# A change to a kernel

A Trainium2 kernel in raw Bass. Each change is traced through the code before it is run; then its result is given, and at the end why.

## The inputs

The reference program's inputs, by name, type and shape:

~~~text
x: float32 [1250, 1024]
src: int32 [21250]
dst: int32 [21250]
edge_weight: float32 [21250]
L0_gnn_bias: float32 [1024]
L1_gnn_rms_w: float32 [1024]
L1_gnn_W_down: float32 [1024, 256]
L1_gnn_Wl: float32 [256, 256]
L1_gnn_Wr: float32 [256, 256]
L1_gnn_att: float32 [4, 64]
L1_gnn_W_up: float32 [256, 1024]
L2_gnn_W: float32 [1024, 1024]
L2_gnn_b: float32 [1024]
L3_gnn_W_self0: float32 [1024, 1024]
L3_gnn_W_neigh0: float32 [1024, 1024]
L3_gnn_b0: float32 [1024]
L3_gnn_W_self1: float32 [1024, 1024]
L3_gnn_W_neigh1: float32 [1024, 1024]
L3_gnn_b1: float32 [1024]
~~~

## The kernel

This version passes the check below. Parts that the changes do not touch are left out, as marked.

~~~python
from contextlib import ExitStack
import concourse.bass as bass
from concourse import mybir
DT = mybir.dt
F32, F32R, I32 = DT.float32, DT.float32r, DT.int32
ALU = mybir.AluOpType
ACT = mybir.ActivationFunctionType
AX = mybir.AxisListType
P = 128
NODES, EDGES = 1250, 21250
FEAT, HID, HEADS = 1024, 256, 4
HEAD_DIM = HID // HEADS
BLOCKS = -(-NODES // P)
ROWS = BLOCKS * P
KB = FEAT // P
HALF = 512
PART = P // 2
QUAD = HALF // P
PAIR = 2 * P
SUB = 55
SUBS = -(-NODES // SUB)
SUB_TILES = 8
WINDOW = SUB_TILES * P
GROUP = 32
ROW_GROUPS = 6
FINE = 8
ROW_FINES = GROUP // FINE * ROW_GROUPS
ROW_EDGES = GROUP * ROW_GROUPS
ROUNDS = -(-P * ROW_EDGES // WINDOW)
EDGES_HELD = (ROUNDS + 1) * WINDOW + P * ROW_EDGES
CELL = 11
CELL_VIEW = 2 * P
CELL_COLS = CELL * BLOCKS
BATCH = 4
BATCHES = -(-NODES // (CELL * BATCH))
CELLS = BATCH * BATCHES
# ... lines 37 to 42 stand in the diff
FAR_EDGE = 32768.0
NO_NODE = 4 * ROWS
EPS = 1e-5
RMS_EPS = 1e-6
SLOPE = 0.2
BOUND = 40.0
BIG_ROOT = 2.0 ** 50
class Memory:
    def __init__(self, nc, ctx, stage):
        self.nc, self.ctx, self.stage, self.named, self.gathered = nc, ctx, stage, [], []
    def sb(self, name, shape, dtype=F32, side=None):
        return self.ctx.enter_context(self.nc.sbuf_tensor(f"{self.stage}_{name}", shape, dtype, side=side))
    def ps(self, name, shape):
        return self.ctx.enter_context(self.nc.psum_tensor(f"{self.stage}_{name}", shape, F32))
    def sem(self, name):
        self.named.append(self.ctx.enter_context(self.nc.semaphore(f"{self.stage}_{name}")))
        return self.named[-1]
    def sems(self, name, n=2):
        return [self.sem(f"{name}{i}") for i in range(n)]
    def block(self, gpsimd_works=False):
        self.ctx.callback(self.clear)
        return self.ctx.enter_context(self.nc.Block(no_gpsimd_drain=not gpsimd_works))
    def clear(self):
        numbers = sorted(sem.num for sem in self.named)
        ends = [n for n in numbers if n + 1 not in numbers]
        if self.gathered:
            low = min(sem.num for sem in self.gathered)
            self.nc.gpsimd.dma_reset(range(low, low + len(self.gathered)))
        for first, last in zip([n for n in numbers if n - 1 not in numbers], ends):
            self.nc.gpsimd.sem_clear(range(first, last + 1))
        self.nc.all_engine_barrier(sem_only=True)
def find_ranges(nc, dve, nodes, hit, spans, starts, count, groups):
    wide = [P, count, groups]
    nc.vector.tensor_tensor(hit[:, 0], nodes[:, 1, :].unsqueeze(2).to_broadcast(wide),
                            spans[:, 0, :].unsqueeze(1).to_broadcast(wide), ALU.is_ge)
    nc.vector.tensor_tensor(hit[:, 1], nodes[:, 0, :].unsqueeze(2).to_broadcast(wide),
                            spans[:, 1, :].unsqueeze(1).to_broadcast(wide), ALU.is_le)
    dve.drain()
    nc.vector.tensor_tensor(hit[:, 0], hit[:, 0], hit[:, 1], ALU.mult)
    dve.drain()
    nc.vector.tensor_tensor(hit[:, 1], hit[:, 0], starts[:, 1, :].unsqueeze(1).to_broadcast(wide), ALU.mult)
    nc.vector.tensor_tensor(hit[:, 0], hit[:, 0], starts[:, 0, :].unsqueeze(1).to_broadcast(wide), ALU.mult)
    dve.drain()
def setup(nc, io, g, edge_fields):
    with ExitStack() as ctx:
        m = Memory(nc, ctx, "setup")
        iota_i = m.sb("iota_i", [P, ROWS], I32)
        row_i = m.sb("row_i", [P, 1], I32)
        cell_i = m.sb("cell_i", [P, CELLS], I32)
        start_i = m.sb("start_i", [P, ROW_GROUPS], I32)
        row = g["row"]
        dst_held = m.sb("dst_held", [P, ROW_GROUPS, GROUP], I32)
        spans = m.sb("spans", [P, 2, ROW_GROUPS])
        starts = m.sb("starts", [P, 2, ROW_GROUPS])
        cell_nodes = m.sb("cell_nodes", [P, 2, CELLS])
        cell_hit = m.sb("cell_hit", [P, 2, CELLS, ROW_GROUPS])
        found = [m.sb(f"found{n}", [P, P]) for n in range(2)]
        most = [m.sb(f"most{n}", [P, 1]) for n in range(2)]
        cell_first = m.sb("cell_first", [P, 1])
        cell_span = m.sb("cell_span", [P, 1])
        rounds = m.sb("rounds", [1, 1])
        found_t = [m.ps(f"found_t{n}", [P, P]) for n in range(2)]
        most_t = m.ps("most_t", [1, P])
        ranges_loaded, made, ident_step, ident_made, iota_made = (
            m.sem(n) for n in "ranges_loaded made ident_step ident_made iota_made".split())
        found_ready, found_turned, most_ready, most_turned = (
            m.sem(n) for n in "found_ready found_turned most_ready most_turned".split())
        one_ready, row_made = m.sem("one_ready"), m.sem("row_made")
        block = m.block(gpsimd_works=True)
        @block.sync
        def _(sp):
            sp.dma_start(dst_held[:, :, :].rearrange("p g n -> p (g n)"), io["dst_by_row"])\
                .then_inc(ranges_loaded, 16)
        @block.gpsimd
        def _(pool):
            pool.iota(cell_i[:, :], pattern=[[CELL, CELLS]], base=0, channel_multiplier=0).then_inc(made, 1)
            pool.iota(start_i[:, :], pattern=[[GROUP, ROW_GROUPS]], base=0, channel_multiplier=ROW_EDGES)\
                .then_inc(made, 1)
            pool.iota(row_i[:, :], pattern=[[0, 1]], base=0, channel_multiplier=1).then_inc(made, 1)
# ... lines 122 to 126 left out
            for b in range(CLEARED_BY_POOL):
                pool.iota(g["weights_held"][0:CELL_COLS, b, :].bitcast(I32), pattern=[[0, BATCH * P]], base=0,
                          channel_multiplier=0)
            pool.wait_ge(row_made, 1)
            gather_fields(nc, g, edge_fields, g["fields_landed"])
        @block.scalar
        def _(act):
            act.wait_ge(one_ready, 1)
            for part in range(2):
                nc.scalar.activation(g["counts_t"][:, part * BLOCKS // 2:(part + 1) * BLOCKS // 2, :],
                                     g["one"][:, :].unsqueeze(2).to_broadcast([P, BLOCKS // 2, ROWS]), ACT.Copy,
                                     scale=0.0)
            nc.scalar.activation(g["weights_held"][0:CELL_COLS, CLEARED_BY_POOL:, :],
                                 g["one"][0:CELL_COLS, :].unsqueeze(2)
                                 .to_broadcast([CELL_COLS, WEIGHT_BATCHES - CLEARED_BY_POOL, BATCH * P]), ACT.Copy,
                                 scale=0.0)
        @block.vector
        def _(dve):
            nc.vector.memset(g["one"][:, :], 1.0).then_inc(one_ready, 1)
            nc.vector.memset(g["eps"][:, :], EPS)
            nc.vector.memset(g["rms_eps"][:, :], RMS_EPS)
            for n in range(2):
                nc.vector.memset(found[n][:, :], 0.0)
            dve.wait_ge(made, 3)
            nc.vector.tensor_copy(cell_nodes[:, 0, :], cell_i[:, :])
            nc.vector.tensor_copy(starts[:, 0, :], start_i[:, :])
            nc.vector.tensor_copy(row[:, :], row_i[:, :])
            dve.drain()
            nc.vector.tensor_scalar(cell_nodes[:, 1, :], cell_nodes[:, 0, :], float(CELL - 1), None, ALU.add)
            nc.vector.tensor_scalar(starts[:, 1, :], starts[:, 0, :], float(GROUP), None, ALU.add)
            nc.vector.tensor_scalar(g["cell_base"][:, :], row[:, :], float(CELL), None, ALU.mult)
            dve.drain()
            nc.vector.tensor_scalar(starts[:, 0, :], starts[:, 0, :], -1.0, FAR_EDGE, ALU.mult, ALU.add)
            dve.wait_ge(ranges_loaded, 16)
            nc.vector.tensor_reduce(spans[:, 0, :], dst_held[:, :, :], AX.X, ALU.min)
            nc.vector.tensor_reduce(spans[:, 1, :], dst_held[:, :, :], AX.X, ALU.max)
            dve.drain()
            find_ranges(nc, dve, cell_nodes, cell_hit, spans, starts, CELLS, ROW_GROUPS)
            for n in range(2):
                nc.vector.tensor_reduce(found[n][:, 0:CELLS], cell_hit[:, n], AX.X, ALU.max).then_inc(found_ready, 1)
            dve.wait_ge(iota_made, 1)
            nc.vector.tensor_copy(g["iota"][:, :], iota_i[:, :])
            dve.wait_ge(found_turned, 2)
            for n in range(2):
                nc.vector.tensor_reduce(most[n][:, :], found_t[n][:, :], AX.X, ALU.max)
            dve.drain()
            nc.vector.tensor_scalar(cell_first[:, :], most[0][:, :], -1.0, FAR_EDGE, ALU.mult, ALU.add)
            dve.drain()
            nc.vector.tensor_scalar(cell_first[:, :], cell_first[:, :], float(P * ROW_EDGES - GROUP), None, ALU.min)
            dve.drain()
            nc.vector.tensor_scalar(g["cell_row"][:, :], cell_first[:, :], 1.0 / GROUP, None, ALU.mult)\
                .then_inc(row_made, 1)
            nc.vector.tensor_tensor(cell_span[:, :], most[1][:, :], cell_first[:, :], ALU.subtract)\
                .then_inc(most_ready, 1)
            nc.vector.tensor_scalar(g["pick"][:, :, :],
                                    g["iota"][:, 0:QUADS * HEADS].unsqueeze(2).to_broadcast([P, QUADS * HEADS, PART]),
                                    row[:, :], None, ALU.is_equal)
            dve.wait_ge(most_turned, 1)
            nc.vector.tensor_reduce(rounds[:, :], most_t[:, :], AX.X, ALU.max)
            dve.drain()
            nc.vector.tensor_scalar(rounds[:, :], rounds[:, :], 1.0 / CELL_VIEW, 0.5 - 0.5 / CELL_VIEW, ALU.mult, ALU.add)
            dve.drain()
            nc.vector.tensor_scalar(rounds[:, :], rounds[:, :], 1.0, None, ALU.max)
            dve.drain()
            nc.vector.tensor_copy(g["rounds"][:, 0:1], rounds[:, :])
        @block.tensor
        def _(pe):
            pe.wait_ge(ident_made, 1)
            for n in range(2):
                pe.wait_ge(found_ready, n + 1)
                nc.tensor.transpose(found_t[n][:, :], found[n][:, :], g["ident"][:, :]).then_inc(found_turned, 1)
            pe.wait_ge(most_ready, 1)
            nc.tensor.matmul(most_t[:, :], cell_span[:, :], g["ident"][:, :], start=True, stop=True)\
                .then_inc(most_turned, 1)
def gather_fields(nc, g, edge_fields, landed):
    nc.gpsimd.indirect_dma_start(g["fields"][:, :, :].rearrange("g e f -> g (e f)"), None,
                                 edge_fields.rearrange("(r n) f -> r (n f)", n=GROUP),
                                 bass.IndirectOffsetOnAxis(g["cell_row"][0:CELLS, :], 0)).then_inc(landed, 16)
def load_table(nc, g, function):
# ... lines 206 to 214 stand in the diff
        m = Memory(nc, ctx, "build")
        fields = g["fields"]
        key, part, weight = (fields[:, :, n].bitcast(F32) for n in range(FIELDS))
        src_high = m.sb("src_high", [CELLS, CELL_VIEW], I32)
        edge_key = m.sb("edge_key", [P, CELLS, 2])
        edge_src = m.sb("edge_src", [P, CELLS, 2])
        edge_weight = m.sb("edge_weight", [P, CELLS, 2])
        key_hot = [m.sb(f"key_hot{s}", [P, 2 * BATCH, CELL_COLS], F32R) for s in range(2)]
        src_hot = [m.sb(f"src_hot{s}", [P, 2 * BATCH, P], F32R) for s in range(2)]
        src_weight = [m.sb(f"src_weight{s}", [P, 2 * BATCH, P]) for s in range(2)]
        ones = m.sb("ones", [P, P], F32R)
        unread = m.sb("unread", [P, 2, P])
        count_ps = [m.ps(f"count_ps{s}", [P, BATCH * CELL_COLS]) for s in range(2)]
        weight_ps = [m.ps(f"weight_ps{s}", [CELL_COLS, BATCH * P]) for s in range(2)]
        turn_ps = [m.ps(f"turn_ps{s}", [P, HALF]) for s in range(2)]
        degree_ps = m.ps("degree_ps", [P, 2, PAIR])
        next_landed, row_moved = m.sem("next_landed"), m.sem("row_moved")
        m.gathered = [next_landed]
        key_made, part_made, fields_turned, weight_turned, weight_kept = (
            m.sem(n) for n in "key_made part_made fields_turned weight_turned weight_kept".split())
        src_ready, key_ready, weighted_ready, counted, cells_done, added, weight_out = (
            m.sem(n) for n in "src_ready key_ready weighted_ready counted cells_done added weight_out".split())
        degrees_summed, degrees_taken, rooted, weight_stored, counts_stored = (
            m.sem(n) for n in "degrees_summed degrees_taken rooted weight_stored counts_stored".split())
        raw_ready = m.sems("raw_ready", KB)
        first_ready = m.sem("first_ready")
        block = m.block(gpsimd_works=True)
        @block.gpsimd
        def _(pool):
            nc.gpsimd.tensor_scalar(g["cell_row"][:, :], g["cell_row"][:, :], CELL_VIEW // GROUP, None, ALU.add)\
                .then_inc(row_moved, 1)
            pool.wait_ge(row_moved, 1)
            pool.wait_ge(fields_turned, 4)
            pool.wait_ge(weight_turned, 2)
            gather_fields(nc, g, edge_fields, next_landed)
            pool.wait_ge(next_landed, 16)
        @block.sync
        def _(sp):
            def load_weights(k):
# ... lines 254 to 274 stand in the diff
            sp.wait_ge(counts_stored, 16 * BLOCKS)
        @block.vector
        def _(dve):
            nc.vector.memset(ones[:, :].bitcast(F32), 1.0)
            dve.wait_ge(g["fields_landed"], 16)
            nc.vector.tensor_scalar(src_high[:, :], fields[:, :, 1], 7, None, ALU.logical_shift_right)
            nc.vector.tensor_scalar(key, fields[:, :, 0], g["cell_base"][0:CELLS, :], float(BLOCKS),
                                    ALU.subtract, ALU.mult)
            dve.drain()
            nc.vector.tensor_scalar(fields[:, :, 1], fields[:, :, 1], P - 1, None, ALU.bitwise_and)
            nc.vector.tensor_tensor(key, key, src_high[:, :], ALU.add).then_inc(key_made, 1)
            dve.drain()
            nc.vector.tensor_copy(part, fields[:, :, 1]).then_inc(part_made, 1)
            dve.wait_ge(fields_turned, 4)
            for n, held in enumerate((edge_key, edge_src)):
                nc.vector.tensor_copy(held[:, :, :].rearrange("p g t -> p t g"),
# ... lines 291 to 321 stand in the diff
                for j in range(2):
                    nc.vector.tensor_tensor_reduce(unread[:, j, :], degree_ps[:, pair % 2, j * P:(j + 1) * P],
                                                   g["ident"][:, :], 1.0, 0.0, ALU.mult, ALU.add,
                                                   g["degree"][:, 2 * pair + j:2 * pair + j + 1])\
                        .then_inc(degrees_taken, 1)
            mark_sources(0)
            for b in range(BATCHES):
# ... lines 329 to 335 stand in the diff
                for pair in range(BLOCKS // 2):
                    if pair_at[pair] + COUNT_LAG + 2 == b:
                        take_degrees(pair)
            for b in range(BATCHES - COUNT_LAG, BATCHES):
                add_counts(b)
            for pair in range(BLOCKS // 2):
                if pair_at[pair] + COUNT_LAG + 2 >= BATCHES:
                    take_degrees(pair)
            dve.drain()
            dve.sem_inc(rooted, 1)
            nc.vector.tensor_scalar(g["inverse"][:, :], g["degree"][:, :], 1.0, None, ALU.max)
            dve.drain()
            nc.vector.reciprocal(g["inverse"][:, :], g["inverse"][:, :])
            dve.wait_ge(rooted, 2)
            nc.vector.reciprocal(g["root"][:, :], g["root"][:, :])
        @block.scalar
        def _(act):
            load_table(nc, g, ACT.Copy)
            act.wait_ge(weight_turned, 2)
            nc.scalar.activation(edge_weight[:, :, :].rearrange("p g t -> p t g"),
# ... lines 356 to 366 stand in the diff
                last.then_inc(weighted_ready, 1)
# ... lines 368 to 378 stand in the diff
                .then_inc(rooted, 1)
        @block.tensor
        def _(pe):
            for n, (held, made) in enumerate(((key, key_made), (part, part_made))):
                pe.wait_ge(made, 1)
                for t in range(2):
                    nc.tensor.transpose(turn_ps[0][:, (2 * n + t) * CELLS:(2 * n + t + 1) * CELLS],
                                        held[:, t * P:(t + 1) * P], g["ident"][0:CELLS, 0:CELLS])\
                        .then_inc(fields_turned, 1)
            pe.wait_ge(g["fields_landed"], 16)
# ... lines 389 to 400 stand in the diff
                                                src_hot[s][:, 2 * c + t, :], key_hot[s][:, 2 * c + t, :],
# ... lines 402 to 410 stand in the diff
                                                    key_hot[s][:, 2 * c + t, :].bitcast(F32),
# ... lines 412 to 423 stand in the diff
                                            start=(a == 0), stop=(a == BLOCKS - 1))
                last.then_inc(degrees_summed, 1)
            pe.wait_ge(weight_kept, 1)
            for b in range(BATCHES + 1):
                if b < BATCHES:
                    add_cells(b)
                for pair in range(BLOCKS // 2):
                    if pair_at[pair] + COUNT_LAG + 1 == b:
                        add_degrees(pair)
            for pair in range(BLOCKS // 2):
                if pair_at[pair] + COUNT_LAG + 1 > BATCHES:
                    add_degrees(pair)
def gather_half(nc, got, src, a, xl_d, landed):
    for t in range(QUAD):
        nc.gpsimd.indirect_dma_start(got[:, t, :], None, xl_d,
                                     bass.IndirectOffsetOnAxis(src[:, a * QUAD + t:a * QUAD + t + 1], 0))\
            .then_inc(landed, 16)
def picked(g, first, end):
    return g["pick"][:, first:end, :].rearrange("p x n -> p (x n)")
def rows(dram, tile):
    return dram[bass.ds(tile * P, P), :]
class WeightSplit:
    def __init__(self, m, name, dram, width, blocks=KB, scale=None):
        self.dram, self.width, self.blocks, self.scale = dram, width, blocks, scale
        self.slots = blocks
        self.hi = m.sb(f"{name}_hi", [P, blocks, width], F32R)
        self.lo = m.sb(f"{name}_lo", [P, blocks, width], F32R)
        self.raw = m.sb(f"{name}_raw", [P, self.slots, width])
        self.raw_ready = m.sems(f"{name}_raw_ready", self.slots)
        self.raw_free = m.sem(f"{name}_raw_free")
        self.hi_ready = m.sem(f"{name}_hi_ready")
    def load(self, sp):
        for k in range(self.blocks):
            if k >= self.slots:
                sp.wait_ge(self.raw_free, k - self.slots + 1)
            sp.dma_start(self.raw[:, k % self.slots, :], self.dram[k * P:(k + 1) * P, :])\
                .then_inc(self.raw_ready[k % self.slots], 16)
    def high(self, act, nc, blocks=None):
        for k in blocks or range(self.blocks):
            act.wait_ge(self.raw_ready[k % self.slots], 16 * (k // self.slots + 1))
            scale = 1.0 if self.scale is None else self.scale[:, k:k + 1]
            nc.scalar.activation(self.hi[:, k, :], self.raw[:, k % self.slots, :], ACT.Copy, scale=scale)\
                .then_inc(self.hi_ready, 1)
    def low(self, dve, nc):
        for k in range(self.blocks):
            dve.wait_ge(self.hi_ready, k + 1)
            scale = 1.0 if self.scale is None else self.scale[:, k:k + 1]
            nc.vector.scalar_tensor_tensor(out=self.lo[:, k, :], in0=self.raw[:, k % self.slots, :], scalar=scale,
                                           in1=self.hi[:, k, :].bitcast(F32), op0=ALU.mult,
                                           op1=ALU.subtract).then_inc(self.raw_free, 1)
    def wait(self, pe, k):
        pe.wait_ge(self.raw_free, k + 1)
def product(nc, out, hi, lo, split, width=FEAT):
    step = min(width, HALF)
    for k in range(split.blocks):
        split.wait(nc.tensor, k)
        for t, (x, w) in enumerate(((hi, split.hi), (hi, split.lo), (lo, split.hi))):
            for a in range(0, width, step):
                last = nc.tensor.matmul(out[:, a:a + step], x[:, k, :], w[:, k, a:a + step],
                                        start=(k == 0 and t == 0),
                                        stop=(k == split.blocks - 1 and t == 2))
    return last
class Norm:
    def __init__(self, m):
        self.stats = m.sb("ln_stats", [P, 2, 6])
        self.mean_var = m.sb("ln_mean_var", [P, 2])
        self.rstd = m.sb("ln_rstd", [P, 1])
        self.var_ready, self.std_ready = m.sem("ln_var_ready"), m.sem("ln_std_ready")
    def root(self, act, nc, g, n):
        act.wait_ge(self.var_ready, n)
        nc.scalar.activation(self.rstd[:, :], self.mean_var[:, 1:2], ACT.Sqrt, bias=g["eps"][:, :])\
            .then_inc(self.std_ready, 1)
    def program(self, dve, nc, out, x, n):
        for h in range(2):
            nc.vector.bn_stats(self.stats[:, h, :], x[:, h * HALF:(h + 1) * HALF])
        dve.drain()
        nc.vector.bn_aggr(self.mean_var[:, :], self.stats[:, :, :]).then_inc(self.var_ready, 1)
        dve.wait_ge(self.std_ready, n)
        nc.vector.reciprocal(self.rstd[:, :], self.rstd[:, :])
# ... lines 503 to 505 left out
def front_stage(nc, g, io, w_hi, w_lo, xt_first, x1_d, xl_d, xr_d, loop_d, best, summed, first_src, first_got,
# ... lines 507 to 509 left out
    with ExitStack() as ctx:
# ... lines 511 to 570 left out
        def own_scores(engine, first, end, nodes=PART):
# ... lines 572 to 671 left out
        def _(pe):
            def multiply(tile, half):
                u = tile % 2
                passes = [(part, k) for part in range(3) for k in range(KB)]
                for n in range(half * len(passes) // 2, (half + 1) * len(passes) // 2):
# ... lines 677 to 684 left out
                    held, weight = ((xt_hi, w_hi), (xt_lo, w_hi), (xt_hi, w_lo))[part]
                    for a in range(0, FEAT, HALF):
                        last = nc.tensor.matmul(y_ps[:, a:a + HALF], held[u][:, k, :], weight[:, k, a:a + HALF],
# ... lines 688 to 698 left out
            def multiply_turned(tile):
                pe.wait_ge(s["yt_lo_ready"], tile + 1)
                pe.wait_ge(s["down_ready"], tile)
                product(nc, down_ps, yt_hi, yt_lo, w, width=HID).then_inc(s["down_whole"], 1)
# ... lines 703 to 709 left out
            def multiply_down(tile):
# ... lines 711 to 716 left out
                product(nc, xl_ps, dt_hi, dt_lo, left, width=HID)
                product(nc, xr_ps, dt_hi, dt_lo, right, width=HID).then_inc(s["xl_whole"], 1)
# ... lines 719 to 808 left out
        def _(dve):
# ... lines 810 to 816 left out
            def add_bias(tile):
                u = tile % 2
                dve.wait_ge(x_ready[u], 16 * (tile // 2 + 1))
                nc.vector.tensor_tensor(x[:, u, :], x[:, u, :], bias[:, :], ALU.add).then_inc(s["bias_added"], 1)
            def finish(tile):
# ... lines 822 to 828 left out
                nc.vector.tensor_tensor(y[:, u, :], y_ps[:, :], x[:, u, :], ALU.add).then_inc(s["y_ps_free"], 1)
# ... lines 830 to 851 left out
            def take_heads(tile):
# ... lines 853 to 857 left out
                nc.vector.tensor_tensor(loop_sum[:, :], xr_ps[:, :], xl[:, u, :], ALU.add)\
# ... lines 859 to 865 left out
                nc.vector.tensor_reduce(loop_score[:, u, :].rearrange("p (t k) -> p k t", t=2),
                                        loop_sum[:, :].rearrange("p (k t d) -> p k t d", k=KH, t=2),
                                        AX.X, ALU.add).then_inc(s["xr_whole"], 1)
            def begin_ranges():
# ... lines 870 to 877 left out
                nc.vector.tensor_scalar(sub_nodes[:, 1, :], sub_nodes[:, 0, :], float(SUB - 1), None, ALU.add)
                nc.vector.tensor_scalar(starts[:, 1, :], starts[:, 0, :], float(FINE), None, ALU.add)
                dve.drain()
                nc.vector.tensor_scalar(starts[:, 0, :], starts[:, 0, :], -1.0, FAR_EDGE, ALU.mult, ALU.add)
                dve.drain()
            def number_nodes():
# ... lines 884 to 886 left out
                nc.vector.tensor_copy(g["node"][:, :], node_i[:, :])
# ... lines 888 to 891 left out
                nc.vector.tensor_scalar(g["node"][:, :], g["node"][:, :], lower[:, :], 1.0, ALU.add, ALU.add)
                nc.vector.tensor_scalar(held_row[:, 0:1], row[:, :], lower[:, :], None, ALU.add)
# ... lines 894 to 896 left out
                nc.vector.tensor_scalar(g["node"][:, :], g["node"][:, :], held_row[:, 1:2], -1.0, ALU.mult, ALU.add)
                dve.drain()
                nc.vector.tensor_scalar(g["far_node"][:, :], g["node"][:, :], -BIG_ROOT, None, ALU.mult)
# ... lines 900 to 903 left out
            def limit_edges():
                dve.wait_ge(s["most_turned"], 1)
                nc.vector.tensor_scalar(edge_limits[:, 0:SUBS], most_t[:, 0:SUBS], -1.0, FAR_EDGE, ALU.mult, ALU.add)\
# ... lines 907 to 919 left out
                nc.vector.tensor_scalar(rounds[:, :], rounds[:, :], 1.0 / WINDOW, 0.5 - 0.5 / WINDOW, ALU.mult, ALU.add)
# ... lines 921 to 970 left out
def attention_stage(nc, g, src_d, dst_d, xl_d, xr_d, best, summed, x1_d, mixed_d, fetched, first_src, first_got,
# ... lines 972 to 979 left out
    with nc.Fori(0, rounds) as again, ExitStack() as ctx:
        m = Memory(nc, ctx, "attention")
        def slots(name, shape, dtype=F32, n=2):
# ... lines 983 to 1000 left out
        hot = slots("hot", [P, SUB_TILES + 1, SUB])
# ... lines 1002 to 1004 left out
        nothing = m.sb("nothing", [ROWS - SUB * SUBS, HEAD_DIM])
# ... lines 1006 to 1010 left out
        src_ready, dst_ready, xr_ready, raw_ready = (
# ... lines 1012 to 1033 left out
        def held(j, a):
# ... lines 1035 to 1046 left out
        def _(sp):
            def load(j):
# ... lines 1049 to 1053 left out
                if j >= 1:
                    sp.dma_start(src[j % 3][:, :], src_d[window].rearrange("(p t) -> p t", p=P))\
                        .then_inc(src_ready[j % 3], 16)
# ... lines 1057 to 1068 left out
                held = min(PART, 32 * ((ROWS - j * SUB) // 32))
                for part in range(2):
                    sp.dma_start(xr[j % 3][part * PART:part * PART + held, :].bitcast(F32),
                                 xr_d[part][j * SUB:j * SUB + held, :]).then_inc(xr_ready[j % 3], 16)
# ... lines 1073 to 1085 left out
            def load_ahead():
                for t, tile in enumerate(fetched.x):
# ... lines 1088 to 1090 left out
                for t, tile in enumerate(fetched.mixed):
# ... lines 1092 to 1103 left out
            for j in range(3, SUBS):
# ... lines 1105 to 1107 left out
                for k, visit in enumerate(FETCH_VISITS):
# ... lines 1109 to 1123 left out
        def _(pool):
            for j in range(SUBS):
                s = j % 3
                if j >= 1:
                    pool.wait_ge(src_ready[s], 16 * (j // 3 + (1 if s else 0)))
                for a in range(QUADS):
# ... lines 1130 to 1132 left out
                    if n >= 1:
                        gather_half(nc, held(j, a), src[s], a, xl_d, got_ready[n % GOT])
# ... lines 1135 to 1139 left out
        def _(pe):
            def messages(i):
# ... lines 1142 to 1151 left out
                for t in range(QUAD):
                    nc.tensor.matmul(message_ps[b][:, t * P:(t + 1) * P], held(j, a)[:, t, k * P:(k + 1) * P],
# ... lines 1154 to 1188 left out
            def mix(j, tiles):
                for t in tiles:
                    if t % QUAD == 0:
                        pe.wait_ge(weighed, QUADS * j + t // QUAD + 1)
                    last = nc.tensor.matmul(mix_ps[j % 2][0:2 * SUB, 0:HEADS * (HEAD_DIM + 1)],
                                            hot[j % 2][:, t:t + 2, :].rearrange("p t n -> p (t n)"),
# ... lines 1195 to 1205 left out
            def multiply_ahead(k):
                if k == 0:
                    pe.wait_ge(ahead_low, 1)
                for p, (turned_rows, w) in enumerate(((ahead_hi, fetched.up_hi), (ahead_hi, fetched.up_lo),
# ... lines 1210 to 1248 left out
        def _(act):
# ... lines 1250 to 1288 left out
            for i in range(LAST + 2 * UNITS):
# ... lines 1290 to 1296 left out
                if q == 0 and j in SPLIT_VISITS:
                    high(SPLIT_VISITS.index(j))
# ... lines 1299 to 1311 left out
        def _(dve):
# ... lines 1313 to 1341 left out
            def find_edges(j):
                dve.wait_ge(dst_ready[j % 4], 16 * (j // 4 + 1))
                shape = [P, SUB_TILES, SUB]
                nc.vector.tensor_tensor(hot[j % 2][:, 0:SUB_TILES, :], g["iota"][:, j * SUB:(j + 1) * SUB].unsqueeze(1)
# ... lines 1346 to 1351 left out
            def weigh(j, half):
# ... lines 1353 to 1355 left out
                nc.vector.tensor_tensor(weighted[b][:, tiles, :, 0:HEAD_DIM].rearrange("p t h d -> p (t h) d"),
                                        held(j, half)[:, :, :].rearrange("p t (h d) -> p (t h) d", h=HEADS),
# ... lines 1358 to 1360 left out
            def finish(j):
# ... lines 1362 to 1369 left out
                nc.vector.tensor_tensor(whole, mix_ps[b][0:SUB, 0:HEADS * (HEAD_DIM + 1)]
                                        .rearrange("p (h d) -> p h d", h=HEADS), whole, ALU.add).then_inc(summed_up, 1)
                dve.wait_ge(summed_up, j + 1)
                nc.vector.tensor_scalar(inverse[:, :], whole[:, :, HEAD_DIM], 1e-16, None, ALU.add).then_inc(guarded, 1)
# ... lines 1374 to 1386 left out
            def finish_ahead():
                dve.wait_ge(ahead_loaded, AHEAD_LOADS)
                dve.wait_ge(up_ahead, 1)
                for a in range(2):
                    half = first_x[:, a * HALF:(a + 1) * HALF]
                    nc.vector.tensor_tensor(half, message_ps[a][:, :], half, ALU.add)
# ... lines 1393 to 1406 left out
            for s in range(2):
                nc.vector.memset(hot[s][:, SUB_TILES, :], 0.0)
# ... lines 1409 to 1412 left out
            for i in range(LAST + 3 * UNITS):
# ... lines 1414 to 1431 left out
                if q == 3 and j in SPLIT_VISITS:
                    low(SPLIT_VISITS.index(j))
# ... lines 1434 to 1455 left out
def layers_stage(nc, g, io, mixed_d, x1_d, x2_d, x3_d, self_d, hidden_d, out_d, fetched):
# ... lines 1457 to 1472 left out
    def output(phase, t):
        return list(STORED).index(phase) * BLOCKS + t
    def turn_number(phase, t):
        return (0 if phase == GCN else 1 + TURNED.index(phase)) * BLOCKS + t
    def sum_number(phase, t):
        return SUMS.index(phase) * BLOCKS + t
    def raw_number(phase, k):
        return KB - SPLIT + list(WEIGHTS).index(phase) * KB + k if phase in WEIGHTS else k - SPLIT
    with ExitStack() as ctx:
# ... lines 1482 to 1525 left out
        def _(sp):
# ... lines 1527 to 1552 left out
            def load_bias(phase):
                before = SIDE_LOADS.index((phase, 0))
# ... lines 1555 to 1557 left out
            def load_rest(phase, t):
                before = REST_LOADS.index((phase, t))
# ... lines 1560 to 1566 left out
            def load_self(phase, t):
                stored(sp, SELF if phase == HIDDEN_SUM else SELF_NEXT, t)
                if t % 2:
                    sp.wait_ge(rest_free, REST_LOADS.index((phase, t)))
                    sp.dma_start(rest[:, :], rows(self_d, t)).then_inc(rest_ready, 16)
                else:
                    sp.wait_ge(side_free, SIDE_LOADS.index((phase, t)))
# ... lines 1574 to 1646 left out
        def _(pe):
# ... lines 1648 to 1658 left out
            def multiply_up(t):
# ... lines 1660 to 1662 left out
                for k in range(KH):
                    for p, (rows_in, w) in enumerate(((mixed_hi, fetched.up_hi), (mixed_hi, fetched.up_lo),
# ... lines 1665 to 1685 left out
            def multiply(phase, t, blocks):
# ... lines 1687 to 1692 left out
                for k in blocks:
                    if t == 0 and (phase != GCN or k >= SPLIT):
                        pe.wait_ge(w_low_ready, raw_number(phase, k) + 1)
                    for p, (rows_in, w) in enumerate(((hi, w_hi), (hi, w_lo), (lo, w_hi))):
# ... lines 1697 to 1770 left out
        def _(act):
            load_table(nc, g, ACT.Sqrt)
            def weight_high(phase, k):
# ... lines 1774 to 1778 left out
                elif phase != GCN and k < KB - 1:
                    act.wait_ge(w_free, TURNED.index(phase - 1) * (KB - 1) + k + 1)
# ... lines 1781 to 1789 left out
            def take_turned(phase, t):
# ... lines 1791 to 1793 left out
                if phase in TURNED and t == 0:
                    act.wait_ge(parts_free, TURNED.index(phase) + 1)
# ... lines 1796 to 1819 left out
            for phase in range(1, PHASES):
                for t in range(BLOCKS):
                    if phase in SUMS and t == LAST and phase + 1 in TURNED:
                        take_turned(phase + 1, 0)
                    if phase in NORMED:
                        norm.root(act, nc, g, NORMED.index(phase) * BLOCKS + t + 1)
# ... lines 1826 to 1835 left out
        def _(dve):
# ... lines 1837 to 1849 left out
            def take_dense(phase, t):
                n = unit(phase, t)
                dve.wait_ge(dense_high, (DENSE.index(phase) // 2) * BLOCKS + t + 1)
# ... lines 1853 to 1855 left out
            def add_loops(t):
                dve.wait_ge(counts_ready[t % 2], 16 * (t // 2 + 1))
                nc.vector.tensor_tensor(counts[t % 2][:, t, :], counts[t % 2][:, t, :].bitcast(F32), g["ident"][:, :],
                                        ALU.add).then_inc(loop_added, 1)
# ... lines 1860 to 1866 left out
            def normalise(phase, t, out):
                norm.program(dve, nc, out, out, NORMED.index(phase) * BLOCKS + t + 1).then_inc(y_ready, 1)
            def finish_up(t):
# ... lines 1870 to 1873 left out
                nc.vector.tensor_tensor(out, up_ps[:, :], up_tile(t), ALU.add).then_inc(up_free, 1)
                dve.drain()
                normalise(GCN, t, out)
            def finish_gcn(t):
                n = unit(GCN_SUM, t)
                out = output_slot(GCN_SUM, t)
                dve.wait_ge(side_ready, 16 * (SIDE_LOADS.index((GCN_SUM, 0)) + 1))
                dve.wait_ge(rest_ready, 16 * (REST_LOADS.index((GCN_SUM, t)) + 1))
                dve.wait_ge(multiplied, n + 1)
                nc.vector.scalar_tensor_tensor(out=out, in0=y_ps[n % 2][:, :], scalar=g["root"][:, t:t + 1],
                                               in1=side[:, :], op0=ALU.mult, op1=ALU.add).then_inc(y_ps_free, 1)
# ... lines 1885 to 1887 left out
                nc.vector.scalar_tensor_tensor(out=out, in0=out, scalar=0.0, in1=rest[:, :], op0=ALU.max,
                                               op1=ALU.add).then_inc(rest_free, 1)
                dve.drain()
                normalise(GCN_SUM, t, out)
            def finish_self(phase, t):
                n = unit(phase, t)
                out = output_slot(phase, t)
                dve.wait_ge(side_ready, 16 * (SIDE_LOADS.index((phase, 0)) + 1))
                dve.wait_ge(multiplied, n + 1)
                nc.vector.tensor_tensor(out, y_ps[n % 2][:, :], side[:, :], ALU.add).then_inc(y_ps_free, 1)
# ... lines 1898 to 1900 left out
                if phase == SELF_NEXT:
                    dve.wait_ge(rest_ready, 16 * (REST_LOADS.index((phase, t)) + 1))
                    nc.vector.tensor_tensor(out, out, rest[:, :], ALU.add).then_inc(rest_free, 1)
                    dve.drain()
                dve.sem_inc(y_ready, 1)
            def finish_sum(phase, t):
                n = unit(phase, t)
                out = output_slot(phase, t)
                if t % 2:
                    dve.wait_ge(rest_ready, 16 * (REST_LOADS.index((phase, t)) + 1))
                    own = rest
                else:
                    dve.wait_ge(side_ready, 16 * (SIDE_LOADS.index((phase, t)) + 1))
                    own = side
                dve.wait_ge(multiplied, n + 1)
                nc.vector.scalar_tensor_tensor(out=out, in0=y_ps[n % 2][:, :], scalar=g["inverse"][:, t:t + 1],
                                               in1=own[:, :], op0=ALU.mult, op1=ALU.add).then_inc(y_ps_free, 1)
# ... lines 1918 to 1923 left out
            def finish_last():
                n, number = unit(LAST_SUM, LAST), len(NORMED) * BLOCKS
                out = output_slot(LAST_SUM, LAST)
                dve.wait_ge(rest_ready, 16 * (REST_LOADS.index((LAST_SUM, LAST)) + 1))
                for h in range(2):
                    columns = slice(h * HALF, (h + 1) * HALF)
                    dve.wait_ge(half_summed, h + 1)
                    nc.vector.scalar_tensor_tensor(out=out[:, columns], in0=y_ps[n % 2][:, columns],
                                                   scalar=g["inverse"][:, LAST:LAST + 1], in1=rest[:, columns],
                                                   op0=ALU.mult, op1=ALU.add)
# ... lines 1934 to 1988 left out
def graph_layers(nc, io, out):
    def dram(name, shape):
        return nc.dram_tensor(name, shape, F32, kind="Internal").ap()
# ... lines 1992 to 1996 left out
    wt_d = dram("wt_d", [WEIGHT_BATCHES * BATCH * CELL, ROWS])
    with ExitStack() as ctx:
# ... lines 1999 to 2014 left out
        with ExitStack() as edges:
            m = Memory(nc, edges, "edges")
            g |= {
                "iota": m.sb("iota", [P, ROWS]),
                "node": m.sb("node", [P, SUBS]),
# ... lines 2020 to 2023 left out
                "row": m.sb("row", [P, 1]),
# ... lines 2025 to 2029 left out
            with ExitStack() as inner:
# ... lines 2031 to 2035 left out
                with ExitStack() as tables:
                    m = Memory(nc, tables, "held")
                    g["counts_t"] = m.sb("counts_t", [P, BLOCKS, ROWS], F32R)
                    g["fields"] = m.sb("fields", [CELLS, CELL_VIEW, FIELDS], I32)
                    g["weights_held"] = m.sb("weights_held", [P, WEIGHT_BATCHES, BATCH * P])
# ... lines 2041 to 2090 left out
~~~

## The check

Each version is built for the chip and then run in the instruction-level simulator with its race detector on. The run must end, and the outputs must be finite and agree with the reference within bounds. A version can fail by a data race, a semaphore race, a deadlock, NaN or inf, wrong values, a read of memory that it has not written, or a refusal by the build. The simulator fills memory that was never written with NaN and refuses most reads of bytes that still belong to an earlier tile.

## Change 1, to the kernel above

~~~diff
--- before.py
+++ after.py
@@ -37,6 +37,7 @@
 WEIGHT_BATCHES = -(-FEAT // (CELL * BATCH))
 CLEARED_BY_POOL = WEIGHT_BATCHES // 2
 CELL_ROUNDS = -(-P * ROW_EDGES // CELL_VIEW)
+EARLY_COUNTS, COUNTS_EVERY = 3, 6
 FIELDS = 3
 KH = HID // P
 QUADS = SUB_TILES // QUAD
@@ -206,9 +207,18 @@
     nc.scalar.activation(g["table_loaded"][:, :], g["one"][:, :], function)
 def build_graph(nc, g, edge_fields, wt_d, w_hi, w_lo, xt_first, xt_d):
     COUNT_LAG = 1
-    whole_at = [min(-(-(j + 1) * P // (CELL * BATCH)), BATCHES) for j in range(BLOCKS)]
-    pair_at = whole_at[1::2]
-    weights_at = [-(-(k + 1) * P // (CELL * BATCH)) for k in range(KB)]
+    order, unweighted = [], list(range(WEIGHT_BATCHES, BATCHES))
+    for b in range(WEIGHT_BATCHES):
+        order.append(b)
+        if b % COUNTS_EVERY == COUNTS_EVERY - 1 and len(unweighted) > BATCHES - WEIGHT_BATCHES - EARLY_COUNTS:
+            order.append(unweighted.pop(0))
+    order += unweighted
+    weights_until = [sum(b < WEIGHT_BATCHES for b in order[:n]) for n in range(BATCHES + 1)]
+    def batches_until(node):
+        return 1 + max(n for n, b in enumerate(order) if b * CELL * BATCH < node)
+    whole_at = [batches_until((j + 1) * P) for j in range(BLOCKS)]
+    pair_at = [max(whole_at[j:j + 2]) for j in range(0, BLOCKS, 2)]
+    weights_at = [batches_until((k + 1) * P) for k in range(KB)]
     high_at = [at + 3 for at in weights_at]
     rounds = nc.values_load(g["rounds"][0:1, 0:1], min_val=1, max_val=CELL_ROUNDS)
     with nc.Fori(0, rounds), ExitStack() as ctx:
@@ -254,21 +264,21 @@
                 sp.dma_start(w_lo[:, k, :].bitcast(F32), wt_d[k * P:(k + 1) * P, 0:FEAT]).then_inc(raw_ready[k], 16)
             sp.dma_start(xt_first[:, :, :].rearrange("p b n -> p (b n)"), rows(xt_d, 0))\
                 .then_inc(first_ready, 16)
-            for b in range(BATCHES):
+            for n, b in enumerate(order):
                 if b < WEIGHT_BATCHES:
-                    sp.wait_ge(weight_out, b + 1)
-                if b in weights_at:
-                    sp.wait_ge(weight_stored, 16 * b)
+                    sp.wait_ge(weight_out, weights_until[n + 1])
+                if n in weights_at:
+                    sp.wait_ge(weight_stored, 16 * weights_until[n])
                 if b < WEIGHT_BATCHES:
                     sp.dma_start(wt_d[b * BATCH * CELL:(b + 1) * BATCH * CELL, :]
                                  .rearrange("(c n) (a s) -> (n a) c s", c=BATCH, s=P),
                                  g["weights_held"][0:CELL_COLS, b, :].rearrange("p (c s) -> p c s", c=BATCH))\
                         .then_inc(weight_stored, 16)
-                if b in weights_at:
-                    load_weights(weights_at.index(b))
+                if n in weights_at:
+                    load_weights(weights_at.index(n))
                 for j in range(BLOCKS):
-                    if whole_at[j] == b + 1:
-                        sp.wait_ge(added, b + 1)
+                    if whole_at[j] == n + 1:
+                        sp.wait_ge(added, n + 1)
                         sp.dma_start(g["counts_d"][j * P:(j + 1) * P, :].rearrange("p (a n) -> p a n", n=P),
                                      g["counts_t"][:, :, j * P:(j + 1) * P].bitcast(F32)).then_inc(counts_stored, 16)
             sp.wait_ge(first_ready, 16)
@@ -291,31 +301,33 @@
                                       turn_ps[0][:, n * 2 * CELLS:(n + 1) * 2 * CELLS]
                                       .rearrange("p (t g) -> p t g", t=2))
             dve.drain()
-            def mark(hot, held, b, width, ready):
+            def mark(hot, held, n, width, ready):
+                b = order[n]
                 wide = [P, 2 * BATCH, width]
                 nc.vector.tensor_tensor(
                     hot[:, :, :], g["iota"][:, 0:width].unsqueeze(1).to_broadcast(wide),
                     held[:, b * BATCH:(b + 1) * BATCH, :].rearrange("p g t -> p (g t)").unsqueeze(2).to_broadcast(wide),
                     ALU.is_equal).then_inc(ready, 1)
-            def mark_sources(b):
-                if b >= 2:
-                    dve.wait_ge(counted, b - 1)
-                    dve.wait_ge(weighted_ready, min(b - 1, WEIGHT_BATCHES))
-                mark(src_hot[b % 2], edge_src, b, P, src_ready)
-            def mark_keys(b):
-                if b >= 2:
-                    dve.wait_ge(cells_done, b - 1)
-                mark(key_hot[b % 2], edge_key, b, CELL_COLS, key_ready)
-            def add_counts(b):
+            def mark_sources(n):
+                if n >= 2:
+                    dve.wait_ge(counted, n - 1)
+                    dve.wait_ge(weighted_ready, weights_until[n - 1])
+                mark(src_hot[n % 2], edge_src, n, P, src_ready)
+            def mark_keys(n):
+                if n >= 2:
+                    dve.wait_ge(cells_done, n - 1)
+                mark(key_hot[n % 2], edge_key, n, CELL_COLS, key_ready)
+            def add_counts(n):
+                b = order[n]
                 nodes = slice(b * BATCH * CELL, (b + 1) * BATCH * CELL)
                 held = g["counts_t"][:, :, nodes]
-                dve.wait_ge(counted, b + 1)
-                nc.vector.tensor_tensor(held, count_ps[b % 2][:, :].rearrange("p (n a) -> p a n", a=BLOCKS),
+                dve.wait_ge(counted, n + 1)
+                nc.vector.tensor_tensor(held, count_ps[n % 2][:, :].rearrange("p (n a) -> p a n", a=BLOCKS),
                                         held.bitcast(F32), ALU.add).then_inc(added, 1)
-            def add_weights(b):
-                held = g["weights_held"][0:CELL_COLS, b, :]
-                dve.wait_ge(cells_done, b + 1)
-                nc.vector.tensor_tensor(held, weight_ps[b % 2][:, :], held, ALU.add).then_inc(weight_out, 1)
+            def add_weights(n):
+                held = g["weights_held"][0:CELL_COLS, order[n], :]
+                dve.wait_ge(cells_done, n + 1)
+                nc.vector.tensor_tensor(held, weight_ps[n % 2][:, :], held, ALU.add).then_inc(weight_out, 1)
             def take_degrees(pair):
                 dve.drain()
                 dve.wait_ge(degrees_summed, pair + 1)
@@ -329,7 +341,7 @@
                 mark_keys(b)
                 if b + 1 < BATCHES:
                     mark_sources(b + 1)
-                if 1 <= b <= WEIGHT_BATCHES:
+                if b >= 1 and order[b - 1] < WEIGHT_BATCHES:
                     add_weights(b - 1)
                 if b >= COUNT_LAG:
                     add_counts(b - COUNT_LAG)
@@ -356,11 +368,11 @@
                                  turn_ps[1][:, 0:2 * CELLS].rearrange("p (t g) -> p t g", t=2), ACT.Copy)\
                 .then_inc(weight_kept, 1)
             act.wait_ge(weight_kept, 1)
-            def weigh_hot(b):
-                s = b % 2
-                act.wait_ge(src_ready, b + 1)
-                if b >= 2:
-                    act.wait_ge(cells_done, b - 1)
+            def weigh_hot(n):
+                b, s = order[n], n % 2
+                act.wait_ge(src_ready, n + 1)
+                if n >= 2:
+                    act.wait_ge(cells_done, n - 1)
                 for t in range(2 * BATCH):
                     last = nc.scalar.activation(src_weight[s][:, t, :], src_hot[s][:, t, :].bitcast(F32), ACT.Copy,
                                                 scale=edge_weight[:, b * BATCH + t // 2, t % 2:t % 2 + 1])
@@ -368,11 +380,11 @@
             def split_weights(k):
                 act.wait_ge(raw_ready[k], 16)
                 nc.scalar.activation(w_hi[:, k, :], w_lo[:, k, :].bitcast(F32), ACT.Copy)
-            for b in range(BATCHES):
-                if b < WEIGHT_BATCHES:
-                    weigh_hot(b)
+            for n in range(BATCHES + 3):
+                if n < BATCHES and order[n] < WEIGHT_BATCHES:
+                    weigh_hot(n)
                 for k in range(KB):
-                    if high_at[k] == b:
+                    if high_at[k] == n:
                         split_weights(k)
             act.wait_ge(rooted, 1)
             nc.scalar.activation(g["root"][:, :], g["degree"][:, :], ACT.Sqrt, bias=g["one"][:, :])\
@@ -389,12 +401,12 @@
             for t in range(2):
                 nc.tensor.transpose(turn_ps[1][:, t * CELLS:(t + 1) * CELLS], weight[:, t * P:(t + 1) * P],
                                     g["ident"][0:CELLS, 0:CELLS]).then_inc(weight_turned, 1)
-            def add_cells(b):
-                s = b % 2
-                pe.wait_ge(src_ready, b + 1)
-                pe.wait_ge(key_ready, b + 1)
-                if b >= 2:
-                    pe.wait_ge(added, b - 1)
+            def add_cells(n):
+                b, s = order[n], n % 2
+                pe.wait_ge(src_ready, n + 1)
+                pe.wait_ge(key_ready, n + 1)
+                if n >= 2:
+                    pe.wait_ge(added, n - 1)
                 for c in range(BATCH):
                     for t in range(2):
                         last = nc.tensor.matmul(count_ps[s][:, c * CELL_COLS:(c + 1) * CELL_COLS],
@@ -402,9 +414,9 @@
                                                 start=(t == 0), stop=(t == 1))
                 last.then_inc(counted, 1)
                 if b < WEIGHT_BATCHES:
-                    pe.wait_ge(weighted_ready, b + 1)
-                    if b >= 2:
-                        pe.wait_ge(weight_out, b - 1)
+                    pe.wait_ge(weighted_ready, weights_until[n + 1])
+                    if n >= 2:
+                        pe.wait_ge(weight_out, weights_until[n - 1])
                     for c in range(BATCH):
                         for t in range(2):
                             last = nc.tensor.matmul(weight_ps[s][:, c * P:(c + 1) * P],
@@ -412,12 +424,12 @@
                                                     src_weight[s][:, 2 * c + t, :], start=(t == 0), stop=(t == 1))
                     last.then_inc(cells_done, 1)
                 else:
-                    pe.wait_ge(counted, b + 1)
+                    pe.wait_ge(counted, n + 1)
                     pe.sem_inc(cells_done, 1)
             def add_degrees(pair):
                 pe.wait_ge(added, pair_at[pair])
-                if pair >= 2:
-                    pe.wait_ge(degrees_taken, 2 * (pair - 1))
+                if pair >= 1:
+                    pe.wait_ge(degrees_taken, 2 * pair)
                 for a in range(BLOCKS):
                     last = nc.tensor.matmul(degree_ps[:, pair % 2, :], ones[:, :],
                                             g["counts_t"][:, a, pair * PAIR:(pair + 1) * PAIR],
~~~

### Trace

**Step 1. The diff, hunk by hunk.**
- Constants: `EARLY_COUNTS, COUNTS_EVERY = 3, 6`.
- Schedule: `order`, `weights_until` and `batches_until` are new; `whole_at`, `pair_at`, `weights_at` and `high_at` are recomputed.
- SP: positions n replace batches b; waits on `weight_out`, `weight_stored`, `added`; stores to `wt_d` and `counts_d`.
- DVE: buffer parity and semaphore counts go by n; `edge_*`, `counts_t` and `weights_held` are indexed by `order[n]`.
- DVE loop: the condition for `add_weights`.
- ACT: `weigh_hot(n)`, and a loop of `BATCHES + 3`.
- PE: `add_cells(n)`, and `add_degrees` waits for `2 * pair` from pair 1.

No shape or allocation changes.

**Step 2. The schedule.** BATCHES = ceil(1250/44) = 29, WEIGHT_BATCHES = ceil(1024/44) = 24, CELLS = 116. `unweighted` is 24..28, popped while its length exceeds 2: after b=5, 11 and 17, not after 23. So `order` = 0–5, 24, 6–11, 25, 12–17, 26, 18–23, 27, 28: 29 entries, each batch once. Unweighted positions are 6, 13, 20, 27, 28.

`whole_at` = [3,6,10,13,17,20,24,27,27,29]. For node 1152 the batches are 0..26 and the largest position is 26 (batch 23), giving 27. `pair_at` = [6,13,20,27,29]. `weights_at` = [3,6,10,13,17,20,24,27], all distinct, so `.index(n)` is unambiguous. `high_at` = [6,9,13,16,20,23,27,30].

**Step 3. SP weight stores and loads.** Does a load of `wt_d` see every row? At n=3 the wait is 16*3 with exactly three stores issued, batches 0..2, rows 0..131; block 0 needs 0..127. At n=13, 12 stores cover rows to 527, against 511. At n=24, 21 stores cover rows to 923, against 895. At n=27, 24 stores cover 1055, against 1023. Each wait comes before the store of its own position, so the value is the total issued, the full completion count the Trainium skill's DMA page asks for. `weight_out` at `weights_until[n + 1]` counts the `add_weights` calls through n. At n=6 no store happens and only the load runs.

**Step 4. Counts stores.** At n=26, `whole_at` matches j=7 and j=8, both after `added` 27. Columns 1024..1151 take batches 23..26, at positions 26, 6, 13, 20: all added. j=9 waits for 29, and columns 1276..1279 hold setup's zeros. Can a later add touch a column being stored? j=0 leaves while batch 3 writes from 132; j=8 leaves while batch 27 writes from 1188. The columns are disjoint. Ten stores meet `16 * BLOCKS`.

**Step 5. Hot buffers across an unweighted position.** `mark_sources(8)` rewrites `src_hot[0]`, last used at n=6 (batch 24). It waits for `counted` 7 and `weighted_ready` `weights_until[7]` = 6. ACT never read position 6, and its read for n=4 is the fifth increment. `mark_sources(9)` rewrites slot 1, used at n=7: `counted` 8, `weighted_ready` 7, which is `weigh_hot(7)`. `mark_keys(8)` waits for `cells_done` 7, which PE raises only after `pe.wait_ge(counted, n + 1)` with n=6. `weigh_hot(7)` rewrites `src_weight[1]` after `cells_done` 6, the weight matmul of n=5. At the end, `mark_sources(28)` waits for `weights_until[27]` = 24, which the 24 `weigh_hot` calls reach.

**Step 6. PSUM slots.** `count_ps[n % 2]` holds 440 fp32, one bank; `add_cells(n)` waits for `added` n-1, the reader of n-2. `weight_ps[s]` fills a bank. PE at n=7 waits for `weight_out` >= `weights_until[6]` = 6, so `add_weights(5)` has read slot 1. At n=8 it waits for `weights_until[7]` = 6; slot 0 was last read by `add_weights(4)`, the fifth. The readers wait for `cells_done` n+1.

**Step 7. Do the two kinds of `cells_done` increment race?** They now alternate: matmul (n=5), `pe.sem_inc` (n=6), matmul (n=7). Before the `sem_inc`, PE waits for `counted` 7, raised by a matmul issued after n=5's weight matmul; the Trainium skill's tensor-engine page states that matmuls start and end in program order, so the value is 6. The next weight matmul is dispatched only after the sequencer has run the `sem_inc`. Value 7 therefore means position 6, 8 means position 7.

**Step 8. Degrees.** `degree_ps` is 2*256*4 = 2048 bytes, so both pairs share a bank and DVE's read must not overlap PE's write. PE adds pairs at b = 8, 15, 22, 29, and pair 4 after the loop (31 > 29; pair 3's 29 is not > 29, so it runs once). DVE takes at b = 9, 16, 23, then pairs 3 and 4 after the loop (30, 32 >= 29). Pair 3's take now falls after `added` 29, so `added` would not order it before pair 4's matmuls; `pe.wait_ge(degrees_taken, 2 * pair)` does, with 8. Two increments per pair make that pairs 0..3.

Could that wait hang? Pair 1 at PE b=15 needs 2, from DVE b=9, which needs PE only through `add_degrees(0)` at b=8. Pair 2 needs 4 from DVE b=16. Pair 3 needs 6 from b=23. Pair 4 needs 8 from `take_degrees(3)`, which needs `degrees_summed` 4, already raised. Inputs: pair 3 waits for `added` 27, covering columns 768..1023.

**Step 9. Main ring.** DVE at b=7: `mark_keys(7)` needs `cells_done` 6; `mark_sources(8)` needs `counted` 7, from `add_cells(6)`, whose inputs were marked at DVE b=5 and 6 and whose `added` 5 came at b=5. `order[6]` = 24 skips `add_weights`; `add_counts(6)` needs `counted` 7. At b=27 `add_weights(26)` is the 24th; b=28 skips position 27, and the tail adds count 28. No cycle.

ACT at n=30 waits for `raw_ready[7]`, issued by SP at n=27 after `weight_out` 24 and `added` 27. `weigh_hot(26)` is already behind ACT. In mid-run, n=6 waits for block 0, loaded at n=3 after `weight_out` 4 and four positions' work. The range of 32 reaches 30, so all eight splits run before the `rooted` wait, and DVE does not depend on them.

**Step 10. Indexing.** `order[n]` in ACT is guarded by `n < BATCHES`. `edge_src` and `edge_key` use b up to 28, cells 112..115 of 116. `weights_held` is reached only with `order[n]` < 24. Operands and engines are as before.

**Step 11. Weighing.** No fault was found. The riskiest new access is pair 4's write into the shared degree bank beside DVE's late read of pair 3, closed by `pe.wait_ge(degrees_taken, 2 * pair)`. Next is the alternating `cells_done`, closed by the `counted` wait and PE's order. The forecast is a pass.

Verdict before the run: it passes the check (chance of passing: 90 in 100).

### Result

The version passed the check. It also gave the right result on a Trainium2 chip.

## Why change 1 passed

A near version failed with a data race:

~~~text
PsumBankConflict: PSUM bank conflict (core 0): DVE READ(build_degree_ps) and the earlier PE WRITE(build_degree_ps) both use PSUM bank 6, partitions 0-31, and nothing orders them: the earlier instruction is PE instruction #483 and engine DVE is only synchronized with PE instructions through #473.
Prior Instruction I-1488 :  PE Matmult out=[dt.float32@build_degree_ps_set:[[512, 128], [1, 256]]] in=[dt.float32r@held_counts_t_set+12544:[[12800, 128], [1, 256]], dt.float32r@build_ones_set:[[128, 128], [1, 128]]] start_tensor_calc=False stop_tensor_calc=True tile_size=(128, 128) tile_position=(0, 0)  update:S[build_degrees_summed]++1
[cut]
~~~

From that version to this one:

~~~diff
--- before.py
+++ after.py
@@ -429,6 +429,6 @@
             def add_degrees(pair):
                 pe.wait_ge(added, pair_at[pair])
-                if pair >= 2:
-                    pe.wait_ge(degrees_taken, 2 * (pair - 1))
+                if pair >= 1:
+                    pe.wait_ge(degrees_taken, 2 * pair)
                 for a in range(BLOCKS):
                     last = nc.tensor.matmul(degree_ps[:, pair % 2, :], ones[:, :],
~~~

Changing the order moves `pair_at` to [6, 13, 20, 27, 29]. DVE takes pair 3 at `pair_at[pair] + COUNT_LAG + 2`, which is 30. It therefore falls after the loop, behind the last `add_counts`. Pair 4's matmuls on PE wait for `added` 29, and that no longer implies that pair 3 has been read.

Both halves of `degree_ps` make up one 2048-byte bank, so the different `pair % 2` gives no protection. `pe.wait_ge(degrees_taken, 2 * pair)` asks for 8, the two reads of each of pairs 0 to 3.

The near version asked for `2 * (pair - 1)`, which is 6, so pair 3's reads stayed unordered. Its message fits: the matmul's source offset 12544 is 9 * 1280 + 1024, so a = 9 and pair 4. PE #473 is ten matmuls before #483, the end of pair 3, to which `degrees_summed` had synchronized DVE.

The old kernel had `pair_at` [6, 12, 18, 24, 29] and took pair 3 at b = 27, before the add that raised `added` to 29. That order protected it.

The deciding rule, that two engines may not use one bank and quadrant unordered, comes from the message and the Trainium skill's PSUM page. The near version on a chip: not run.

The trace in hindsight. The forecast was right. Step 8 decided it: it found that `degree_ps` fills one bank, that pair 3's take moved behind `added` 29, and that `degrees_taken` 8 orders it before pair 4. The near version's message names exactly this pair of accesses. Recounting `order`, `whole_at`, `weights_until`, the store rows and the PE and DVE positions gives the trace's values. One statement in step 9 is false: DVE does depend on the eight splits, because `dve.wait_ge(rooted, 2)` needs the increment that ACT makes only after them. No cycle follows, since the splits need only SP's loads and the `weight_out` and `added` counts that DVE raised before that wait. The other steps hold. The pass settles, for the simulator, the doubts about `cells_done` in step 7 and about a cycle in steps 8 and 9; the chip run gave the right result too.

To carry over. When a reordered schedule moves a reader past the event that implicitly ordered it, recount every writer's wait for that reader, and count PSUM halves that share a bank as one resource between two engines.
